# A change to a kernel

A Trainium2 kernel in Tile. Each change is traced through the code before it is run; then its result is given, and at the end why.

## The inputs

From the reference program:

~~~python
kernel_name = 'mk_adj_preln_d1_adj_256_c98efe'
def setup_inputs(seed: int = 0):
    np.random.seed(seed)
    _w = jnp.asarray
    def _rec_inputs():
        import jax
        import jax.numpy as jnp
        _gk = jax.random.key(seed)
        x = 7.22e-05 + 1 * jax.random.normal(jax.random.fold_in(_gk, 1), (32, 512, 256), jnp.float32)
        _w = (1.0 + jnp.arange(512, dtype=jnp.float32)) ** -0.5
        _w = _w / _w.mean()
        _pij = jnp.clip(0.0625 * _w[:, None] * _w[None, :], 0.0, 1.0)
        _a = jax.random.uniform(jax.random.fold_in(_gk, 2), (32, 512, 512)) < _pij
        _a = jnp.logical_or(_a, jnp.swapaxes(_a, -1, -2))
        _a = jnp.logical_or(_a, jnp.eye(512, dtype=bool))
        _af = _a.astype(jnp.float32)
        adj = _af
        return x, adj
    x, adj = _rec_inputs()
    def _L0_gnn_setup():
        import jax, jax.numpy as jnp
        import numpy as np
        from jax import lax
        DIM = 256
        EPS = 1e-05
        def _bn(h, g, b, m, v):
            scale = g / jnp.sqrt(v + EPS)
            return h * scale[None, :, None] + (b - m * scale)[None, :, None]
        def _conv1d(h, w, pad):
            return lax.conv_general_dilated(h, w, window_strides=(1,), padding=[(pad, pad)], dimension_numbers=('NCH', 'OIH', 'NCH'))
        key = jax.random.key(seed)
        ks = jax.random.split(key, 16)
        bs, n, d = (16, 2048, DIM)
        s = 0.05
        return {'x': jax.random.normal(ks[0], (bs, n, d), jnp.float32), 'mask': jnp.ones((bs, n, n), jnp.float32), 'w_se': jax.random.normal(ks[1], (3, d), jnp.float32) * s, 'b_se': jnp.zeros((3,), jnp.float32), 'conv1_w': jax.random.normal(ks[2], (d, d, 1), jnp.float32) * s, 'bn1_g': jnp.ones((d,), jnp.float32), 'bn1_b': jnp.zeros((d,), jnp.float32), 'bn1_m': jnp.zeros((d,), jnp.float32), 'bn1_v': jnp.ones((d,), jnp.float32), 'conv2_w': jax.random.normal(ks[3], (d, d, 17), jnp.float32) * s, 'bn2_g': jnp.ones((d,), jnp.float32), 'bn2_b': jnp.zeros((d,), jnp.float32), 'bn2_m': jnp.zeros((d,), jnp.float32), 'bn2_v': jnp.ones((d,), jnp.float32), 'w_msg': jax.random.normal(ks[4], (d, d), jnp.float32) * s, 'b_msg': jnp.zeros((d,), jnp.float32), 'w_ih': jax.random.normal(ks[5], (3 * d, 2 * d), jnp.float32) * s, 'b_ih': jnp.zeros((3 * d,), jnp.float32), 'w_hh': jax.random.normal(ks[6], (3 * d, d), jnp.float32) * s, 'b_hh': jnp.zeros((3 * d,), jnp.float32)}
    _L0_gnn_all = _L0_gnn_setup()
    _L0_gnn_in = {k: v for k, v in _L0_gnn_all.items() if k in ('w_se', 'b_se', 'conv1_w', 'bn1_g', 'bn1_b', 'bn1_m', 'bn1_v', 'conv2_w', 'bn2_g', 'bn2_b', 'bn2_m', 'bn2_v', 'w_msg', 'b_msg', 'w_ih', 'b_ih', 'w_hh', 'b_hh', )}
    del _L0_gnn_all
    return {
        "x": x,
        "adj": adj,
        "L0_gnn_w_se": _L0_gnn_in["w_se"],
        "L0_gnn_b_se": _L0_gnn_in["b_se"],
        "L0_gnn_conv1_w": _L0_gnn_in["conv1_w"],
        "L0_gnn_bn1_g": _L0_gnn_in["bn1_g"],
        "L0_gnn_bn1_b": _L0_gnn_in["bn1_b"],
        "L0_gnn_bn1_m": _L0_gnn_in["bn1_m"],
        "L0_gnn_bn1_v": _L0_gnn_in["bn1_v"],
        "L0_gnn_conv2_w": _L0_gnn_in["conv2_w"],
        "L0_gnn_bn2_g": _L0_gnn_in["bn2_g"],
        "L0_gnn_bn2_b": _L0_gnn_in["bn2_b"],
        "L0_gnn_bn2_m": _L0_gnn_in["bn2_m"],
        "L0_gnn_bn2_v": _L0_gnn_in["bn2_v"],
        "L0_gnn_w_msg": _L0_gnn_in["w_msg"],
        "L0_gnn_b_msg": _L0_gnn_in["b_msg"],
        "L0_gnn_w_ih": _L0_gnn_in["w_ih"],
        "L0_gnn_b_ih": _L0_gnn_in["b_ih"],
        "L0_gnn_w_hh": _L0_gnn_in["w_hh"],
        "L0_gnn_b_hh": _L0_gnn_in["b_hh"],
    }
~~~

## The kernel

This version passes the check below.

~~~python
from contextlib import ExitStack
import concourse.bass as bass
import concourse.tile as tile
from concourse import mybir
from concourse.masks import make_identity
from concourse._compat import with_exitstack
F32 = mybir.dt.float32
AF = mybir.ActivationFunctionType
ALU = mybir.AluOpType
PSUM = bass.MemoryType.PSUM
P = 128
EPS = 1e-5
TAPS = 17
PAD = 8
_VECS = [
    ("bn1_g", 2), ("bn1_b", 2), ("bn1_m", 2), ("bn1_v", 2),
    ("bn2_g", 2), ("bn2_b", 2), ("bn2_m", 2), ("bn2_v", 2),
    ("b_ih", 6), ("b_hh", 6),
]
_COL = {}
_NCOL = 0
for _n, _w in _VECS:
    _COL[_n] = _NCOL
    _NCOL += _w
from itertools import islice
G = 4
U = 29
Q = 18
STARTS = (0, 116, 251, 386, 522, 657, 792, 928)
NG = len(STARTS) - 1
UG = max(j - i for i, j in zip(STARTS, STARTS[1:]))
PER = (STARTS[-1] - STARTS[1]) / (NG - 1) / U
TURNED = 8
LEAD = 9
ORDER = (3, 0, 4, 2, 1)
GSCALE = (0.5, -0.5, -1.0 / 6.0, 1.0 / 6.0, 1.0)
@with_exitstack
def kernel_body(
    ctx: ExitStack,
    tc: tile.TileContext,
    x: bass.AP,
    adj: bass.AP,
    vecs: bass.AP,
    b_se: bass.AP,
    b_msg: bass.AP,
    w_se: bass.AP,
    w_msg: bass.AP,
    conv1_w: bass.AP,
    conv2_w: bass.AP,
    w_ih: bass.AP,
    w_hh: bass.AP,
    out: bass.AP,
):
    nc = tc.nc
    B, N, D = x.shape
    NT = N // P
    ND = D // P
    NH, NZ, RV = ND * UG, 2 * ND * UG, ND * (UG + 1)
    def sizes(g):
        nu = STARTS[g + 1] - STARTS[g]
        return nu, ND * nu, 2 * ND * nu, ND * (nu + 1)
    const = ctx.enter_context(tc.tile_pool(name="const", bufs=1))
    front = ctx.enter_context(tc.tile_pool(name="front", bufs=2))
    cv = ctx.enter_context(tc.tile_pool(name="cv", bufs=1))
    dram = ctx.enter_context(tc.tile_pool(name="dram", bufs=1, space=bass.MemoryType.DRAM))
    cps = ctx.enter_context(tc.tile_pool(name="cps", bufs=1, space=PSUM))
    bps = ctx.enter_context(tc.tile_pool(name="bps", bufs=1, space=PSUM))
    acc = ctx.enter_context(tc.tile_pool(name="acc", bufs=2, space=PSUM))
    gps = ctx.enter_context(tc.tile_pool(name="gps", bufs=3, space=PSUM))
    ctx.enter_context(tc.manual_schedule())
    late = None
    now = 5.0
    LAG = 0.6
    def elements(t):
        n = 1
        for k in t.shape[1:]:
            n *= k
        return n
    class Engine:
        def __init__(self, engine, fixed, each):
            self.engine, self.fixed, self.each, self.free = engine, fixed, each, 0.0
        def behind(self, other):
            self.free = max(self.free, other.free + 0.1)
        def __getattr__(self, name):
            def issue(*tiles, **more):
                size = max(elements(t) for t in tiles if hasattr(t, "shape"))
                self.free = max(self.free, now) + self.fixed + self.each * size
                getattr(self.engine, name)(*tiles, **more)
            return issue
    dve, act = Engine(nc.vector, 0.12, 0.00108), Engine(nc.scalar, 0.16, 0.0009)
    def matmul(ps, lhsT, rhs, **more):
        nonlocal now
        now += max(0.22, elements(ps) / 600.0)
        nc.tensor.matmul(ps, lhsT, rhs, **more)
    def turn(ps, a):
        nonlocal now
        now += 0.11
        nc.tensor.transpose(ps, a, ident)
    def matmul_sum(ps, pairs):
        for i, (lhsT, rhs) in enumerate(pairs):
            matmul(ps, lhsT, rhs, start=(i == 0), stop=(i == len(pairs) - 1))
    def bank():
        return gps.tile([P, N], F32, name="ps_g")
    LATER = []
    def later(t, f):
        LATER.append((t, f))
        LATER.sort(key=lambda e: e[0])
    def settle():
        while LATER:
            LATER.pop(0)[1]()
    XS, HT, HB, HR, HG, XN, XR = {}, {}, {}, {}, {}, {}, {}
    NORMS, NORM_AT = {}, {}
    ARRIVES = (0.0, 7.0, 11.0, 13.0)
    HD = {b: dram.tile([P, ND, N], F32, name=f"hd{b}") for b in range(B)}
    XD_ = {b: dram.tile([N, D], F32, name=f"xd{b}") for b in range(TURNED, B)}
    CD = {b: dram.tile([P, ND, N], F32, name=f"cd{b}") for b in range(B)}
    ND_ = {(b, d): dram.tile([P, N], F32, name=f"nd{b}_{d}") for b in range(B) for d in range(ND)}
    begun = told = 0
    def fetch(b, xs=None):
        XS[b] = front.tile([P, NT, D], F32, name="x_sb", bufs=2) if xs is None else xs
        step = NT // 2 if b == 0 else NT
        for c in range(0, NT, step):
            nc.sync.dma_start(
                XS[b][:, c : c + step], x[b].rearrange("(c p) d -> p c d", p=P)[:, c : c + step]
            )
    def load(b, xs=None):
        if b not in XS:
            fetch(b, xs)
        NORMS[b] = norm(b)
        NORM_AT[b] = max(now + 7.0, 50.0) if b >= G else ARRIVES[b]
    def load_row(b):
        HR[b] = front.tile([P, ND, N], F32, name="hT", bufs=2)
        nc.sync.dma_start(HR[b], HD[b])
    def load_graph(b):
        if b < B and b not in HG and begun > b:
            HG[b] = front.tile([P, ND, N], F32, name="hTg", bufs=1)
            nc.sync.dma_start(HG[b], HD[b])
    def load_gates(b):
        if b >= B or b in HB:
            return
        HB[b] = late.tile([P, ND, N], F32, name="hTb", bufs=2)
        nc.sync.dma_start(HB[b], HD[b])
    def load_conv(b):
        if b < B and b not in XC and evacuated.get(b, 1e9) <= now:
            XC[b] = late.tile([P, ND, N], F32, name="xconv", bufs=2)
            nc.sync.dma_start(XC[b], CD[b])
    def load_sums(b, d):
        if b < B and (b, d) not in XN:
            XN[b, d] = late.tile([P, N], F32, name="xnb", bufs=2)
            nc.sync.dma_start(XN[b, d], ND_[b, d])
    fetch(0)
    fetch(1)
    vec = const.tile([P, _NCOL], F32)
    nc.sync.dma_start(vec, vecs)
    w1 = const.tile([P, ND, D], F32)
    nc.sync.dma_start(w1, conv1_w)
    prep_ctx = ExitStack()
    prep = prep_ctx.enter_context(tc.tile_pool(name="prep", bufs=1))
    wraw = prep.tile([P, ND, 2, 3, 3, D], F32)
    nc.gpsimd.memset(wraw[:, :, 0, 0, 0, :], 0.0)
    wflat = wraw.rearrange("p i a b c o -> p i (a b c) o")
    wmsg = const.tile([P, ND, D + 3], F32)
    bmsg = const.tile([P, D + 3], F32)
    ident = const.tile([P, P], F32)
    make_identity(nc, ident)
    mhalf = const.tile([P, 4], F32)
    nc.gpsimd.memset(mhalf, -0.5)
    def rsqrt(dst, var):
        n = dst.shape[-1]
        t = front.tile([P, 4], F32, name="veps")
        dve.tensor_scalar(t[:, :n], var, EPS, None, op0=ALU.add)
        nc.gpsimd.tensor_tensor(dst, t[:, :n], mhalf[:, :n], op=ALU.pow)
    def bn_affine(name):
        g, bb, m, v = (vec[:, _COL[f"{name}_{k}"] : _COL[f"{name}_{k}"] + ND] for k in "gbmv")
        sc = const.tile([P, ND], F32, name=f"{name}_scale")
        sh = const.tile([P, ND], F32, name=f"{name}_shift")
        rs = front.tile([P, ND], F32, name="bn_rs")
        rsqrt(rs, v)
        dve.tensor_tensor(sc, g, rs, op=ALU.mult)
        t = front.tile([P, ND], F32, name="bn_t")
        dve.tensor_tensor(t, m, sc, op=ALU.mult)
        dve.tensor_tensor(sh, bb, t, op=ALU.subtract)
        return sc, sh
    h1 = const.tile([P, Q * RV], F32)
    def input_of(g):
        return h1[:, : Q * sizes(g)[3]].rearrange("p (q i v) -> p q i v", q=Q, i=ND)
    def zeros(g):
        at = input_of(g)
        for b in range(B + 1):
            v = U * b - STARTS[g]
            if 0 <= v <= sizes(g)[0]:
                nc.gpsimd.memset(at[:, : Q if v == sizes(g)[0] else LEAD, :, v : v + 1], 0.0)
                if v > 0:
                    nc.gpsimd.memset(at[:, Q - 1 : Q, :, v - 1 : v], 0.0)
    zeros(0)
    class Graphs:
        def __init__(self):
            self.masks, self.asked = {}, 0
            self.aug = front.tile([P, NT, 5], F32, name="aug", bufs=1)
            self.augr = front.tile([P, NT, 4, 32], F32, name="augr", bufs=1)
            self.augl = front.tile([P, NT, 32], F32, name="augl", bufs=1)
            nc.gpsimd.memset(self.aug, 1.0)
            nc.gpsimd.memset(self.augr, 0.0)
            nc.gpsimd.memset(self.augl, -1.0)
            self.left = front.tile([P, P], F32, name="left", bufs=1)
            self.right = front.tile([P, N], F32, name="right", bufs=1)
        def ask(self, more):
            for k in range(self.asked, min(self.asked + more, NT * B)):
                b, c = k // NT, k % NT
                m = self.masks[b, c] = front.tile([P, N], F32, name="m_sb", bufs=4)
                rows = adj[b].rearrange("(k i) m -> i k m", i=32)
                if b < TURNED:
                    nc.sync.dma_start(m, adj[b, c * P : (c + 1) * P, :])
                for g in range(P // 32 if b >= TURNED else 0):
                    at = c * P + 32 * g
                    nc.sync.dma_start(
                        m[32 * g : 32 * g + 32, :].rearrange("i (k j) -> i k j", j=32),
                        rows[:, :, at : at + 32],
                    )
                self.asked = k + 1
    gr = Graphs()
    def norm(b):
        xs = XS[b]
        st = front.tile([P, NT, 6], F32, name="st")
        mv = front.tile([P, NT, 2], F32, name="mv")
        rstd = front.tile([P, NT], F32, name="rstd")
        shift = front.tile([P, NT], F32, name="shift")
        step = NT // 2 if b == 0 else NT
        for c in range(NT):
            dve.bn_stats(st[:, c, :], xs[:, c, :])
            dve.bn_aggr(mv[:, c, :], st[:, c, :])
            if (c + 1) % step == 0:
                rsqrt(rstd[:, c + 1 - step : c + 1], mv[:, c + 1 - step : c + 1, 1])
            if c % 2:
                yield dve.free + 2.0 if c == NT - 1 else 0.0
        for c0 in range(0, NT, step):
            k = slice(c0, c0 + step)
            dve.scalar_tensor_tensor(
                shift[:, k], mv[:, k, 0], -1.0, rstd[:, k], op0=ALU.mult, op1=ALU.mult
            )
            yield dve.free + 0.2
            for c in range(c0, c0 + step):
                act.activation(
                    xs[:, c, :], xs[:, c, :], AF.Identity if b < TURNED else AF.Relu,
                    bias=shift[:, c : c + 1], scale=rstd[:, c : c + 1],
                )
                if c % 2:
                    yield act.free + LAG
    def norm_some(b):
        if now < NORM_AT[b]:
            return False
        NORM_AT[b] = next(NORMS[b], NORM_AT[b])
        if NORMS[b].gi_frame is None:
            del NORMS[b]
        return True
    def norm_t(b, d):
        xn = XS[b]
        if d == 0:
            HT[b] = front.tile([P, ND, N], F32, name="hT", bufs=2)
        ps = bank()
        for c in range(NT):
            turn(ps[:, c * P : (c + 1) * P], xn[:, c, d * P : (d + 1) * P])
        act.activation(HT[b][:, d, :], ps, AF.Relu)
        if d == ND - 1:
            XS.pop(b)
            nc.gpsimd.dma_start(HD[b], HT[b])
    def conv1(g, b, o):
        hT = HT[b] if g == 0 else HR[b]
        v0, at = U * b - STARTS[g], input_of(g)
        first, last = max(0, -v0), min(U, sizes(g)[0] - v0)
        n0 = Q * first - LEAD if first else 0
        n1 = Q * last + LEAD if last < U else N
        ps = bank()
        matmul_sum(
            ps[:, : n1 - n0],
            [(w1[:, i, o * P : (o + 1) * P], hT[:, i, n0:n1]) for i in range(ND)],
        )
        full = N // Q if last == U else last + 1
        parts = [
            (slice(LEAD, Q), first, full - first, Q * first),
            (slice(0, LEAD), max(first, 1), min(last + 1, U) - max(first, 1), Q * max(first, 1) - LEAD),
        ]
        for q, v, k, n in parts:
            src = bass.AP(ps.tensor, ps.offset + n - n0, [ps.ap[0], (1, LEAD), (Q, k)])
            act.activation(
                at[:, q, o, v0 + v : v0 + v + k], src, AF.Relu,
                bias=bn1_sh[:, o : o + 1], scale=bn1_sc[:, o : o + 1],
            )
        if last == U:
            act.activation(
                at[:, LEAD : LEAD + N - Q * full, o, v0 + full], ps[:, Q * full - n0 : n1 - n0],
                AF.Relu, bias=bn1_sh[:, o : o + 1], scale=bn1_sc[:, o : o + 1],
            )
    def fives(src, n, rv, new, again=None):
        flat = src.rearrange("p q e -> p (q e)")
        def get(k, some=n):
            return src[:, k : k + 3 * some - 2 : 3, :]
        def sub(dst, a, b):
            some = n if a < 3 else n - 1
            dve.tensor_tensor(dst[:, :some, :], get(a, some), get(b, some), op=ALU.subtract)
            if a > 2:
                at = [src[:, 3 * n - 3 + b, :], flat[:, (b - 3) * rv + 1 : (b - 2) * rv + 1]]
                dve.tensor_tensor(
                    dst[:, some, :], flat[:, (a - 3) * rv + 1 : (a - 2) * rv + 1], at[b > 2],
                    op=ALU.subtract,
                )
        def less2(dst, a, b):
            dve.scalar_tensor_tensor(dst, a, -2.0, b, op0=ALU.mult, op1=ALU.add)
        d1 = new()
        sub(d1, 3, 1)
        yield d1
        t = new()
        sub(t, 2, 0)
        yield None
        less2(t, t, d1)
        yield t
        if not again:
            t = new()
        sub(t, 4, 2)
        yield None
        less2(t, d1, t)
        yield t
        f2 = new()
        sub(f2, 3, 2)
        yield None
        t = new()
        sub(t, 2, 1)
        yield None
        less2(t, t, f2)
        yield t
        less2(f2, get(1), f2)
        yield f2
    def phases(name, n, rv, bufs):
        t = cv.tile([P, n * RV], F32, name=name, bufs=bufs)
        return t[:, : n * rv].rearrange("p (q e) -> p q e", e=rv)
    def operands(g):
        rv = sizes(g)[3]
        h = h1[:, : Q * rv].rearrange("p (q e) -> p q e", q=Q)
        for x1 in fives(h, 6, rv, lambda: phases("x1", 6, rv, 2), again=True):
            yield None
            if x1 is not None:
                yield from fives(x1, 2, rv, lambda: phases("x2", 2, rv, 6))
    def ends(x2, rv):
        xd = phases("xd", 2, rv, 2)
        d0 = x2[:, 0, :]
        d02 = bass.AP(d0.tensor, d0.offset, [d0.ap[0], (1, 2), (1, rv)])
        dve.tensor_tensor(
            xd, d02, x2[:, 1:2, :].to_broadcast([P, 2, rv]), op=ALU.subtract
        )
        return xd
    WD = [dram.tile([P, 3, ND, D], F32, name=f"wd{n}") for n in range(25)]
    def taps_of(get, new, inplace):
        t = new()
        dve.scalar_tensor_tensor(t, get(1), 2.0, get(0), op0=ALU.mult, op1=ALU.add)
        dve.scalar_tensor_tensor(t, get(2), 4.0, t, op0=ALU.mult, op1=ALU.add)
        yield t
        yield get(0)
        yield get(2)
        t = new()
        dve.tensor_tensor(t, get(0), get(1), op=ALU.subtract)
        dve.tensor_tensor(t, t, get(2), op=ALU.add)
        yield t
        s = t if inplace else new()
        dve.scalar_tensor_tensor(s, get(1), 2.0, t, op0=ALU.mult, op1=ALU.add)
        yield s
    WS, W_AT = [], []
    def new_w():
        return cv.tile([P, 3, ND, D], F32, name="w", bufs=3)
    def weights_first():
        outer = [
            taps_of(
                lambda k, i=i: wraw[:, i, :, :, k, :],
                lambda i=i: prep.tile([P, 2, 3, D], F32, name=f"g{i}", bufs=1),
                True,
            )
            for i in range(ND)
        ]
        for j1 in ORDER:
            g = []
            for o in outer:
                g.append(next(o))
                yield 0.0
            inner = [
                taps_of(
                    lambda k, i=i: g[i][:, :, k, :],
                    lambda i=i: prep.tile([P, 2, D], F32, name=f"gg{i}", bufs=2),
                    False,
                )
                for i in range(ND)
            ]
            for j2 in ORDER:
                gg = []
                for i in range(ND):
                    gg.append(next(inner[i]))
                    yield 0.0
                yield dve.free + 0.1
                w = new_w()
                for i in range(ND):
                    act.activation(
                        w[:, :2, i, :], gg[i], AF.Copy, scale=GSCALE[j1] * GSCALE[j2]
                    )
                nc.scalar.dma_start(WD[len(WS)][:, :2], w[:, :2])
                WS.append(w)
                W_AT.append(act.free + LAG)
                yield 0.0
    def weights_again(m):
        w = new_w()
        k = 2 if m < 50 else 3
        nc.sync.dma_start(w[:, :k], WD[m % 25][:, :k])
        WS.append(w)
        W_AT.append(now + 7.0)
    thirds = set()
    def third_weight(m):
        if m in thirds:
            return
        thirds.add(m)
        w = WS[m]
        dve.tensor_tensor(w[:, 2], w[:, 0], w[:, 1], op=ALU.add)
        later(dve.free + 0.4, lambda: nc.gpsimd.dma_start(WD[m % 25][:, 2], w[:, 2]))
        W_AT[m] = dve.free + LAG
    SUMS = []
    def sum_all():
        while SUMS:
            SUMS.pop(0)()
        settle()
    def summed(g):
        y = None
        _, nh, nz, _ = sizes(g)
        def columns(name, **more):
            return cv.tile([P, NZ], F32, name=name, **more)[:, :nz]
        def add(dst, a, b, op=ALU.add):
            SUMS.append(lambda: dve.tensor_tensor(dst, a, b, op=op))
        def copy(dst, src, scale):
            SUMS.append(lambda: later(
                dve.free + 0.1, lambda: act.activation(dst, src, AF.Copy, scale=scale)
            ))
        def more(dst, a, k, b, op=ALU.add):
            SUMS.append(
                lambda: dve.scalar_tensor_tensor(dst, a, k, b, op0=ALU.mult, op1=op)
            )
        def both(dst, got):
            ps, mid = got
            if mid is None:
                act.activation(dst, ps, AF.Copy)
                return
            dve.tensor_tensor(
                dst.rearrange("p (h n) -> p h n", h=2), ps, mid[:, None, :].to_broadcast([P, 2, nh]),
                op=ALU.add,
            )
        for j1 in ORDER:
            got = yield
            sum_all()
            n3 = columns("n", bufs=2)
            both(n3, got)
            got = yield
            z = cv.tile([P, 3 * NZ], F32, name="z")[:, : 3 * nz].rearrange("p (e n) -> p e n", e=3)
            zends = z[:, 0:3:2, :]
            both(z[:, 0, :], got)
            add(z[:, 0, :], z[:, 0, :], n3)
            got = yield
            both(z[:, 2, :], got)
            more(z[:, 2, :], n3, 4.0, z[:, 2, :])
            got = yield
            n2 = columns("n", bufs=2)
            both(n2, got)
            got = yield
            n1 = z[:, 1, :]
            both(n1, got)
            add(n2, n1, n2, ALU.subtract)
            more(n1, n1, 2.0, n2, ALU.subtract)
            add(zends, zends, n1[:, None, :].to_broadcast([P, 2, nz]))
            more(z[:, 1, :], n3, 2.0, n2)
            if j1 == 3:
                y = cv.tile([P, 9 * NZ], F32, name="y")[:, : 9 * nz].rearrange("p (e f n) -> p e f n", e=3, f=3)
                copy(y[:, :, 0], z, 1.0)
                copy(y[:, :, 1], z, 2.0)
                copy(y[:, :, 2], z, 4.0)
            elif j1 in (0, 4):
                add(y[:, :, j1 // 2], y[:, :, j1 // 2], z)
            else:
                for f in range(3):
                    add(y[:, :, f], y[:, :, f], z, ALU.subtract if (f, j1) == (1, 2) else ALU.add)
        SUMS.append(lambda: EVAC.extend(
            (dve.free + 0.3, y, g, b, o) for b in batches(g) for o in range(ND)
        ))
        yield
    EVAC = []
    def batches(g):
        return range(STARTS[g] // U, (STARTS[g + 1] - 1) // U + 1)
    def evacuate():
        t, y, g, b, o = EVAC[0]
        if now < t or act.free > now + 0.3:
            return False
        EVAC.pop(0)
        nu, nh, _, _ = sizes(g)
        v0 = U * b - STARTS[g]
        first, last = max(0, -v0), min(U, nu - v0)
        c = o * nu + v0 + first
        part = late.tile([P, Q * U], F32, name="part", bufs=3)[:, : Q * (last - first)]
        act.activation(
            part.rearrange("p (u h k) -> p k h u", h=2, k=9),
            y.rearrange("p e f (h n) -> p (e f) h n", h=2)[:, :, :, c : c + last - first],
            AF.Identity, bias=bn2_sh[:, o : o + 1], scale=bn2_sc[:, o : o + 1],
        )
        n0, n1 = Q * first, min(Q * last, N)
        later(act.free + 0.4, lambda: nc.gpsimd.dma_start(CD[b][:, o, n0:n1], part[:, : n1 - n0]))
        if o == ND - 1 and last == U:
            evacuated[b] = act.free + 4.0
        return True
    AHEAD = 3
    XC, evacuated = {}, {}
    X2, X_AT, XD = [], [], {}
    at_product = 0
    freed, made, made_at = -1, 0, 0.0
    def all_operands():
        for g in range(NG):
            yield from operands(g)
    xs = all_operands()
    def operand_some():
        nonlocal freed
        if len(X2) >= min(at_product + 1 + AHEAD, 25 * NG) or len(X2) >= 25 * made:
            return False
        if len(X2) == 25 * (made - 1) and now < made_at:
            return False
        got = next(xs)
        if got is not None:
            X2.append(got)
            X_AT.append(dve.free + LAG)
            if len(X2) % 25 == 21:
                freed = len(X2) // 25
        return True
    prepare, prepare_at = weights_first(), 26.0
    def prepare_some():
        nonlocal prepare_at
        if len(WS) >= 25 or len(WS) >= at_product + 3 or now < prepare_at:
            return False
        prepare_at = next(prepare)
        return True
    def convolution():
        nonlocal at_product
        def product(ps, *terms):
            for o in range(ND):
                matmul_sum(
                    ps[:, o * nu : (o + 1) * nu],
                    [
                        (w[:, k, i, o * P : (o + 1) * P], t[:, at + i * (nu + 1) : at + i * (nu + 1) + nu])
                        for k, t, at in terms
                        for i in range(ND)
                    ],
                )
        done = None
        def hand():
            nonlocal done
            if done is not None:
                got, done = done, None
                sums.send(got)
        for g in range(NG):
            sums = summed(g)
            next(sums)
            nu, nh, nz, rv = sizes(g)
            if g == 0:
                two = cps.tile([P, 2, N], F32, name="ps_c")
            for n in range(25):
                at_product = m = 25 * g + n
                if n == 5:
                    yield lambda: not EVAC
                while 25 <= len(WS) < min(m + 3, 25 * NG):
                    weights_again(len(WS))
                if m == 24:
                    late_pools()
                yield lambda: len(X2) > m and len(WS) > m
                if 25 <= m + 1 < 50 and W_AT[m + 1] <= now:
                    third_weight(m + 1)
                for k in (m, m + 1):
                    if 25 <= k < len(X2) and k not in XD:
                        XD[k] = ends(X2[k], sizes(k // 25)[3])
                        X_AT[k] = dve.free + LAG
                yield max(X_AT[m], W_AT[m])
                if 25 <= m < 50:
                    third_weight(m)
                    yield W_AT[m]
                w, x2 = WS[m], X2[m]
                if g == 0:
                    ps, mid = two[:, n % 2, :nz], None
                    d0, d1, d2 = (x2[:, 0, :], 0), (x2[:, 1, :], 0), (x2[:, 0, :], 1)
                    product(ps[:, :nh], (0, *d0), (1, *d1))
                    hand()
                    yield now
                    product(ps[:, nh:], (0, *d1), (1, *d2))
                else:
                    psb = bps.tile([P, N], F32, name="ps_b")[:, :nh]
                    product(psb, (2, x2[:, 1, :], 0))
                    mid = cv.tile([P, NH], F32, name="mid", bufs=2)[:, :nh]
                    act.activation(mid, psb, AF.Copy)
                    hand()
                    yield now
                    ps = cps.tile([P, 2, N], F32, name="ps_c")[:, :, :nh]
                    for k in range(2):
                        product(ps[:, k, :], (k, XD[m][:, k, :], 0))
                    del XD[m]
                WS[m] = X2[m] = None
                done = ps, mid
                if g > 0:
                    later(now + 0.3, hand)
                at_product = m + 1
                yield now
            hand()
    def late_pools():
        nonlocal late, wih, whh
        prep_ctx.close()
        late = ctx.enter_context(tc.tile_pool(name="late", bufs=1))
        whh = late.tile([P, ND, 3 * D], F32, name="whh")
        wih = late.tile([P, 2 * ND, 3 * D], F32, name="wih")
        nc.sync.dma_start(whh, w_hh)
        nc.sync.dma_start(wih, w_ih)
    wih = whh = None
    def messages(b, msg, c):
        ps = bank()[:, : D + 3]
        matmul_sum(ps, [(HG[b][:, i, c * P : (c + 1) * P], wmsg[:, i, :]) for i in range(ND)])
        dve.tensor_tensor(msg[:, c, :], ps[:, :D], bmsg[:, :D], op=ALU.add)
        dve.tensor_tensor(gr.aug[:, c, :3], ps[:, D:], bmsg[:, D:], op=ALU.add)
        if c % 2:
            m = msg[:, c - 1 : c + 1, :]
            later(dve.free + 0.3, lambda: act.activation(m, m, AF.Relu))
    def factors():
        aug, augl = gr.aug, gr.augl
        sq = front.tile([P, NT, 3], F32, name="sq")
        dve.tensor_tensor(sq, aug[:, :, :3], aug[:, :, :3], op=ALU.mult)
        dve.tensor_reduce(aug[:, :, 4:5], sq, axis=mybir.AxisListType.X, op=ALU.add)
        dve.tensor_scalar(augl[:, :, :3], aug[:, :, :3], 2.0, None, op0=ALU.mult)
        dve.tensor_scalar(augl[:, :, 3:4], aug[:, :, 4:5], -1.0, None, op0=ALU.mult)
        dve.tensor_copy(
            gr.augr[:, :, :, :5], aug[:, :, None, :].to_broadcast([P, NT, 4, 5])
        )
    def factors_t():
        ps = bank()
        turn(ps[:, :P], gr.augl.rearrange("p c k -> p (c k)"))
        act.activation(gr.left, ps[:, :P], AF.Copy)
        ps = bank()
        for c in range(NT):
            turn(ps[:, c * P : (c + 1) * P], gr.augr[:, c].rearrange("p r k -> p (r k)"))
        act.activation(gr.right, ps, AF.Copy)
    def kernel_exp(at):
        nonlocal now
        pss = [bps.tile([P, N], F32, name="ps_b"), bank(), bank(), bank()]
        for c in range(NT):
            k = slice(32 * c, 32 * c + 5)
            nc.tensor.matmul(
                pss[c], gr.left[k, :], gr.right[k, :], start=True, stop=True,
                tile_position=(32 * c, 0),
            )
        now += 1.15
        for c in range(NT):
            act.activation(at[:, c, :], pss[c], AF.Exp)
    def masked(b, at, c):
        if b < TURNED:
            m, ps = gr.masks.pop((b, c)), bank()
            for k in range(NT):
                turn(ps[:, k * P : (k + 1) * P], m[:, k * P : (k + 1) * P])
            part = at[:, :, c * P : (c + 1) * P]
            dve.tensor_tensor(part, ps.rearrange("p (k n) -> p k n", k=NT), part, op=ALU.mult)
            gr.ask(1)
            return
        dve.transpose(gr.right, gr.masks.pop((b, c)))
        dve.tensor_tensor(at[:, c, :], gr.right, at[:, c, :], op=ALU.mult)
        gr.ask(1)
    def gather(b, msg, at, d):
        ps = bank()
        matmul_sum(ps, [(msg[:, c, d * P : (d + 1) * P], at[:, c, :]) for c in range(NT)])
        sums = gr.right if d == 0 else at[:, 0, :]
        act.activation(sums, ps, AF.Copy)
        nc.gpsimd.dma_start(ND_[b, d], sums)
    XB = x.rearrange("b (k i) d -> b i k d", i=32)
    OB = out.rearrange("b (k i) d -> b i k d", i=32)
    def blocks(t, rows, o):
        for g in range(P // 32):
            at = o * P + 32 * g
            nc.sync.dma_start(
                t[32 * g : 32 * g + 32, :].rearrange("i (k j) -> i k j", j=32),
                rows[:, :, at : at + 32],
            )
    def load_res(b, o):
        if b < B and (b, o) not in XR:
            XR[b, o] = late.tile([P, N], F32, name="res", bufs=2)
            blocks(XR[b, o], XB[b], o)
    def begin(b):
        nonlocal begun
        if b >= TURNED:
            yield lambda: b not in NORMS
            xs = XS.pop(b)
            nc.gpsimd.dma_start(XD_[b].rearrange("(c p) d -> p c d", p=P), xs)
            yield now + 7.0
            xb = xs.rearrange("p c d -> p (c d)").rearrange("p (o n) -> p o n", o=ND)
            for o in range(ND):
                blocks(xb[:, o, :], XD_[b].rearrange("(k i) d -> i k d", i=32), o)
            yield now + 8.0
            HT[b] = front.tile([P, ND, N], F32, name="hT", bufs=2)
            for o in range(ND):
                dve.transpose(HT[b][:, o, :], xb[:, o, :])
                if o < ND - 1:
                    yield dve.free
            nc.gpsimd.dma_start(HD[b], HT[b])
            begun = b + 1
            if b + 2 < B:
                load(b + 2)
            return
        if b == 2:
            yield lambda: told > 0
        yield lambda: b not in NORMS
        yield NORM_AT[b]
        for d in range(ND):
            norm_t(b, d)
            if d == ND - 1:
                begun = b + 1
                if b < 2 or b >= G:
                    load(b + (G if b < 2 else 2))
            yield now
    def rows(g, b):
        nonlocal made, made_at
        for o in range(ND):
            conv1(g, b, o)
            if o == ND - 1 and b == batches(g)[-1]:
                made, made_at = g + 1, act.free + LAG
            yield now
        HT.pop(b, None)
    def graph(b):
        nonlocal told
        yield lambda: begun > b
        if b == 0:
            HG[0] = HT[0]
            yield act.free + LAG
        elif b not in HG:
            load_graph(b)
            yield now + 9.0
        msg = front.tile([P, NT, D], F32, name="msg", bufs=1)
        for c in range(NT):
            messages(b, msg, c)
            yield now
        told = b + 1
        factors()
        load_graph(b + 1)
        yield dve.free + LAG
        factors_t()
        yield act.free + LAG
        at = front.tile([P, NT, N], F32, name="at", bufs=1)
        kernel_exp(at)
        yield act.free + 0.3
        for n in range(NT):
            masked(b, at, n)
            if n < NT - 1:
                yield dve.free - 0.2
        settle()
        yield dve.free + LAG
        for d in range(ND):
            gather(b, msg, at, d)
            yield now
    def gates(b):
        load_gates(b)
        load_sums(b, 0)
        load_sums(b, 1)
        hT = HB[b]
        parts = []
        x_in = []
        def cols(o, g):
            return slice(g * D + o * P, g * D + (o + 1) * P)
        def products(ps, o, g, first, last, of, then=None):
            sources = ((whh, 0), (wih, 0), (wih, ND))
            for k in range(first, last):
                w, at = sources[k]
                for i in range(ND):
                    matmul(
                        ps, w[:, at + i, cols(o, g)], hT[:, i, :] if k == 0 else x_in[2 * k - 2 + i],
                        start=(k == of[0] and i == 0), stop=(k == of[1] and i == ND - 1),
                    )
                if k == last - 1 and then is not None:
                    then()
                yield now
        def residual():
            xconv = XC.pop(b)
            dve.tensor_tensor(xconv, xconv, hT, op=ALU.add)
            yield dve.free + 0.3
            act.activation(xconv, xconv, AF.Relu)
            x_in.extend([xconv[:, i, :] for i in range(ND)] + [XN[b, d] for d in range(ND)])
        def mix_next(r, z, o, s):
            act.activation(
                r[:, s], r[:, s], AF.Tanh,
                bias=vec[:, _COL["b_ih"] + 2 * ND + o : _COL["b_ih"] + 2 * ND + o + 1],
            )
            later(act.free + 0.3, lambda: mix_last(r, z, o, s))
        def mix_last(r, z, o, s):
            if s.start == 0:
                parts.append(late.tile([P, N], F32, name="o_sb"))
            t = parts[-1]
            dve.tensor_tensor(t[:, s], hT[:, o, s], r[:, s], op=ALU.subtract)
            dve.tensor_tensor(t[:, s], z[:, s], t[:, s], op=ALU.mult)
            dve.tensor_tensor(r[:, s], r[:, s], t[:, s], op=ALU.add)
            later(dve.free, lambda: leave(r, t, o, s))
        def leave(r, t, o, s):
            dve.transpose(t[:, s], r[:, s])
            y = XR[b, o]
            dve.tensor_tensor(y[:, s], t[:, s], y[:, s], op=ALU.add)
            later(dve.free + 0.4, lambda: store(y, o, s))
        def store(y, o, s):
            for g in range(P // 32):
                at = slice(32 * g, 32 * g + 32)
                queue = nc.gpsimd if s.stop - s.start == N else nc.scalar if g % 2 else nc.sync
                queue.dma_start(
                    OB[b][:, s.start // 32 : s.stop // 32, o * P + 32 * g : o * P + 32 * g + 32],
                    y[at, s].rearrange("i (k j) -> i k j", j=32),
                )
            if s.stop == N:
                del XR[b, o]
        for o in range(ND):
            r = z = None
            def reset():
                nonlocal r
                settle()
                if b == o == 0:
                    load_res(b, o)
                r = late.tile([P, N], F32, name="r", bufs=2)
                act.activation(r, ps_r, AF.Sigmoid, bias=brz[:, o : o + 1])
            def reset_hidden():
                dve.scalar_tensor_tensor(
                    r, ps_h, vec[:, _COL["b_hh"] + 2 * ND + o : _COL["b_hh"] + 2 * ND + o + 1], r,
                    op0=ALU.add, op1=ALU.mult,
                )
            def update():
                nonlocal z
                load_res(b + o, 1 - o)
                z = late.tile([P, N], F32, name="z")
                act.activation(z, ps_z, AF.Sigmoid, bias=brz[:, ND + o : ND + o + 1])
            def mix(s=slice(0, N)):
                dve.tensor_tensor(r[:, s], ps_n[:, s], r[:, s], op=ALU.add)
                later(dve.free + 0.3, lambda r=r, z=z, o=o: mix_next(r, z, o, s))
                if o == ND - 1:
                    load_sums(b + 1, 0)
                    load_sums(b + 1, 1)
            ps_r = acc.tile([P, N], F32, name="ps_acc")
            if o == 0:
                if b not in XC:
                    yield lambda: b in evacuated
                    yield evacuated[b]
                    load_conv(b)
                    yield now + 7.0
                yield from residual()
                yield from products(ps_r, o, 0, 0, 1, (0, 2))
                yield act.free + LAG
            else:
                yield from products(ps_r, o, 0, 0, 1, (0, 2))
            yield from products(ps_r, o, 0, 1, 3, (0, 2), reset)
            ps_h = acc.tile([P, N], F32, name="ps_acc")
            yield from products(ps_h, o, 2, 0, 1, (0, 0), reset_hidden)
            ps_z = acc.tile([P, N], F32, name="ps_acc")
            yield from products(ps_z, o, 1, 0, 3, (0, 2), update)
            if o == 0:
                load_gates(b + 1)
            else:
                load_conv(b + 1)
            ps_n = acc.tile([P, N], F32, name="ps_acc")
            if b < B - 1 or o < ND - 1:
                yield from products(ps_n, o, 2, 1, 3, (1, 2), mix)
                continue
            for h in range(2):
                s = slice(h * N // 2, (h + 1) * N // 2)
                if h > 0:
                    ps_n = acc.tile([P, N], F32, name="ps_acc")
                for j in range(2 * ND):
                    matmul(
                        ps_n[:, s], wih[:, j, cols(o, 2)], x_in[j][:, s],
                        start=(j == 0), stop=(j == 2 * ND - 1),
                    )
                mix(s)
                yield now
            settle()
    turn_of = 0
    def sum_some():
        if not SUMS:
            return False
        SUMS.pop(0)()
        return True
    def norm_ahead(early=0.45):
        for b in list(NORMS)[:2]:
            if (b < G or clock["conv"] >= (b - G) / PER - early) and norm_some(b):
                return True
        return False
    def background():
        nonlocal turn_of
        if norm_ahead(0.25):
            return True
        near = at_product + 2
        first = [(len(WS), prepare_some), (len(X2), operand_some)]
        for n, some in sorted(first, key=lambda e: e[0]):
            if n < near and some():
                return True
        if sum_some():
            return True
        for _ in range(3):
            turn_of += 1
            if (operand_some, norm_ahead, prepare_some)[turn_of % 3]():
                return True
        return False
    def fill():
        while LATER and LATER[0][0] <= now:
            LATER.pop(0)[1]()
        if EVAC:
            evacuate()
        while dve.free < now + 1.5 and background():
            pass
    def all_graphs():
        for b in range(B):
            yield from graph(b)
    def all_begins():
        for b in range(G, B):
            yield lambda: b in XS and not rows_wait
            yield from begin(b)
    rows_wait = False
    def all_rows():
        nonlocal rows_wait
        for b in range(G):
            yield from begin(b)
            yield act.free + LAG
            yield from rows(0, b)
        for g in range(1, NG):
            for b in batches(g):
                yield lambda: freed >= g - 1 and begun > b
                if b == batches(g)[0]:
                    zeros(g)
                rows_wait = True
                load_row(b)
                yield now + 8.0
                yield from rows(g, b)
                rows_wait = False
    def all_gates():
        yield lambda: late is not None
        for b in range(B):
            yield from gates(b)
    streams = {
        "rows": (all_rows(), 1e9, -2.0),
        "begins": (all_begins(), 1.05 * PER, -0.15),
        "graphs": (all_graphs(), 12.25 * PER, 0.0),
        "conv": (convolution(), 80.0, 0.0),
        "gates": (all_gates(), 31.25 * PER, 1.25),
    }
    clock = {name: at for name, (_, _, at) in streams.items()}
    ready = {name: 0.0 for name in streams}
    hold = {name: None for name in streams}
    load(0)
    while 0 in NORMS:
        NORM_AT[0] = next(NORMS[0], -1.0)
        if NORM_AT[0] < 0.0:
            del NORMS[0]
    bn1_sc, bn1_sh = bn_affine("bn1")
    bn2_sc, bn2_sh = bn_affine("bn2")
    brz = const.tile([P, 2 * ND], F32)
    dve.tensor_tensor(
        brz, vec[:, _COL["b_ih"] : _COL["b_ih"] + 2 * ND], vec[:, _COL["b_hh"] : _COL["b_hh"] + 2 * ND],
        op=ALU.add,
    )
    NORM_AT[0] = act.free + LAG
    load(1)
    spare = cv.tile([P, 9 * NZ], F32, name="y")
    for b in (2, 3):
        at = (b - 2) * NT * D
        load(b, spare[:, at : at + NT * D].rearrange("p (c d) -> p c d", d=D))
    nc.sync.dma_start(wmsg[:, :, :D], w_msg)
    nc.sync.dma_start(wmsg[:, :, D:], w_se)
    nc.sync.dma_start(bmsg[:, :D], b_msg.to_broadcast([P, D]))
    nc.sync.dma_start(bmsg[:, D:], b_se.rearrange("k o -> o k").to_broadcast([P, 3]))
    for c in range(ND):
        for k0, k1 in ((0, 9), (9, TAPS)):
            nc.sync.dma_start(wflat[:, c, k0 + 1 : k1 + 1, :], conv2_w[:, c, k0:k1, :])
    gr.ask(4)
    while streams:
        names = [k for k in streams if hold[k] is None or hold[k]()]
        able = [k for k in names if ready[k] <= now]
        if not able:
            now += 0.25
            assert now < 1e4
            fill()
            continue
        name = min(able, key=lambda k: clock[k])
        hold[name], began = None, now
        got = next(streams[name][0], None)
        if got is None:
            del streams[name]
        elif callable(got):
            hold[name] = got
        else:
            ready[name] = got
        if name == "conv":
            clock[name] = at_product / 25 - max(0, at_product - 25 * (NG - 1)) * 0.004
        elif got is not None:
            clock[name] += (now - began) / streams[name][1]
        fill()
_OUT = ((32, 512, 256), "float32")
_L = "L0_gnn_"
def _rows(a):
    import numpy as _np
    a = _np.asarray(a)
    return _np.ascontiguousarray(a.reshape((-1, P) + a.shape[1:]).swapaxes(0, 1))
def kernel(**inputs):
    import numpy as _np
    import concourse.bacc as _bacc
    import concourse.tile as _tile
    from concourse import mybir as _mybir
    from concourse.bass_utils import run_bass_kernel_spmd as _run
    given = {k: _np.asarray(v) for k, v in inputs.items()}
    par = {k[len(_L):]: v for k, v in given.items() if k.startswith(_L)}
    sent = {
        "x": given["x"],
        "adj": given["adj"],
        "vecs": _np.concatenate([par[n].reshape(-1, P).T for n, _ in _VECS], axis=1),
        "b_se": par["b_se"].reshape(3, 1),
        "b_msg": par["b_msg"].reshape(1, -1),
        "w_se": _rows(par["w_se"].T),
        "w_msg": _rows(par["w_msg"].T),
        "conv1_w": _rows(par["conv1_w"][:, :, 0].T),
        "conv2_w": _rows(par["conv2_w"].transpose(1, 2, 0)),
        "w_ih": _rows(par["w_ih"].T),
        "w_hh": _rows(par["w_hh"].T),
    }
    nc = _bacc.Bacc("TRN2", target_bir_lowering=False, num_devices=1)
    arrays, args = {}, []
    for name, a in sent.items():
        a = _np.ascontiguousarray(a)
        arrays[f"in_{name}_dram"] = a
        args.append(nc.dram_tensor(f"in_{name}_dram", a.shape, _mybir.dt.from_np(a.dtype), kind="ExternalInput").ap())
    shape, dtype = _OUT
    args.append(nc.dram_tensor("out_0_dram", shape, _mybir.dt.from_np(_np.dtype(dtype)), kind="ExternalOutput").ap())
    with _tile.TileContext(nc) as tc:
        kernel_body(tc, *args)
    r = _run(nc, [arrays], core_ids=[0])
    return r.results[0]["out_0_dram"]
~~~

## The check

Each version is built for the chip and then run in the instruction-level simulator with its race detector on. The run must end, and the outputs must be finite and agree with the reference within bounds. A version can fail by a data race, a semaphore race, a deadlock, NaN or inf, wrong values, a read of memory that it has not written, or a refusal by the build. The simulator fills memory that was never written with NaN and refuses most reads of bytes that still belong to an earlier tile. Tile gives a tile its slot at its first write; tiles of one tag take their slots in the order in which the code first writes them, while other ready work may be reordered; a deadlock over slots is found when the kernel is built.

## Change 1, to the kernel above

~~~diff
--- before.py
+++ after.py
@@ -144,6 +144,16 @@
         if b < B and b not in XC and evacuated.get(b, 1e9) <= now:
             XC[b] = late.tile([P, ND, N], F32, name="xconv", bufs=2)
             nc.sync.dma_start(XC[b], CD[b])
+            XC_AT[b] = now + 7.0
+    def residual(b):
+        if b not in XC or b in RES or now < XC_AT[b]:
+            return
+        dve.tensor_tensor(XC[b], XC[b], HB[b], op=ALU.add)
+        RES[b] = 1e9
+        def relu():
+            act.activation(XC[b], XC[b], AF.Relu)
+            RES[b] = act.free + LAG
+        later(dve.free + 0.3, relu)
     def load_sums(b, d):
         if b < B and (b, d) not in XN:
             XN[b, d] = late.tile([P, N], F32, name="xnb", bufs=2)
@@ -419,12 +429,14 @@
         later(dve.free + 0.4, lambda: nc.gpsimd.dma_start(WD[m % 25][:, 2], w[:, 2]))
         W_AT[m] = dve.free + LAG
     SUMS = []
-    def sum_all():
-        while SUMS:
+    summed_to = 0
+    def sum_all(to=1e9):
+        nonlocal summed_to
+        while SUMS and summed_to < to:
+            summed_to += 1
             SUMS.pop(0)()
-        settle()
     def summed(g):
-        y = None
+        y, read = None, 0
         _, nh, nz, _ = sizes(g)
         def columns(name, **more):
             return cv.tile([P, NZ], F32, name=name, **more)[:, :nz]
@@ -449,10 +461,12 @@
             )
         for j1 in ORDER:
             got = yield
-            sum_all()
+            sum_all(read)
             n3 = columns("n", bufs=2)
             both(n3, got)
             got = yield
+            sum_all()
+            settle()
             z = cv.tile([P, 3 * NZ], F32, name="z")[:, : 3 * nz].rearrange("p (e n) -> p e n", e=3)
             zends = z[:, 0:3:2, :]
             both(z[:, 0, :], got)
@@ -470,6 +484,7 @@
             more(n1, n1, 2.0, n2, ALU.subtract)
             add(zends, zends, n1[:, None, :].to_broadcast([P, 2, nz]))
             more(z[:, 1, :], n3, 2.0, n2)
+            read = summed_to + len(SUMS)
             if j1 == 3:
                 y = cv.tile([P, 9 * NZ], F32, name="y")[:, : 9 * nz].rearrange("p (e f n) -> p e f n", e=3, f=3)
                 copy(y[:, :, 0], z, 1.0)
@@ -508,7 +523,7 @@
             evacuated[b] = act.free + 4.0
         return True
     AHEAD = 3
-    XC, evacuated = {}, {}
+    XC, XC_AT, RES, evacuated = {}, {}, {}, {}
     X2, X_AT, XD = [], [], {}
     at_product = 0
     freed, made, made_at = -1, 0, 0.0
@@ -775,12 +790,6 @@
                 if k == last - 1 and then is not None:
                     then()
                 yield now
-        def residual():
-            xconv = XC.pop(b)
-            dve.tensor_tensor(xconv, xconv, hT, op=ALU.add)
-            yield dve.free + 0.3
-            act.activation(xconv, xconv, AF.Relu)
-            x_in.extend([xconv[:, i, :] for i in range(ND)] + [XN[b, d] for d in range(ND)])
         def mix_next(r, z, o, s):
             act.activation(
                 r[:, s], r[:, s], AF.Tanh,
@@ -841,10 +850,12 @@
                     yield lambda: b in evacuated
                     yield evacuated[b]
                     load_conv(b)
-                    yield now + 7.0
-                yield from residual()
+                yield XC_AT[b]
+                residual(b)
                 yield from products(ps_r, o, 0, 0, 1, (0, 2))
-                yield act.free + LAG
+                yield lambda: RES[b] < 1e9
+                yield RES[b]
+                x_in.extend([XC[b][:, i, :] for i in range(ND)] + [XN[b, d] for d in range(ND)])
             else:
                 yield from products(ps_r, o, 0, 0, 1, (0, 2))
             yield from products(ps_r, o, 0, 1, 3, (0, 2), reset)
@@ -854,8 +865,9 @@
             yield from products(ps_z, o, 1, 0, 3, (0, 2), update)
             if o == 0:
                 load_gates(b + 1)
+                load_conv(b + 1)
             else:
-                load_conv(b + 1)
+                residual(b + 1)
             ps_n = acc.tile([P, N], F32, name="ps_acc")
             if b < B - 1 or o < ND - 1:
                 yield from products(ps_n, o, 2, 1, 3, (1, 2), mix)
@@ -876,7 +888,7 @@
     def sum_some():
         if not SUMS:
             return False
-        SUMS.pop(0)()
+        sum_all(summed_to + 1)
         return True
     def norm_ahead(early=0.45):
         for b in list(NORMS)[:2]:
@@ -939,7 +951,7 @@
         "begins": (all_begins(), 1.05 * PER, -0.15),
         "graphs": (all_graphs(), 12.25 * PER, 0.0),
         "conv": (convolution(), 80.0, 0.0),
-        "gates": (all_gates(), 31.25 * PER, 1.25),
+        "gates": (all_gates(), 31.25 * PER, 1.5),
     }
     clock = {name: at for name, (_, _, at) in streams.items()}
     ready = {name: 0.0 for name in streams}
~~~

### Trace

1. Hunks in order.
- `load_conv` records `XC_AT[b] = now + 7.0`. A top-level `residual(b)` adds `HB[b]` into `XC[b]` on VectorE and defers the Relu. It touches tags `xconv` and `hTb`, both bufs=2.
- `sum_all(to)` gains the counter `summed_to` and loses `settle()`. `summed` gains `read`.
- The first product of each `j1` flushes only to `read`. The full flush and `settle()` move to the second product. Tags: `n` (2), `z` (1), `y` (1).
- `read = summed_to + len(SUMS)` is set after the last reader of `n2`.
- New dicts `XC_AT` and `RES`.
- The inner `residual` is removed, and with it `XC.pop(b)`.
- `gates`, o == 0: yields on `XC_AT[b]` and `RES[b]`, and `x_in` is filled later.
- `load_conv(b + 1)` moves to o == 0, and `residual(b + 1)` runs at o == 1.
- `sum_some` goes through `sum_all`.
- The starting clock of "gates" goes from 1.25 to 1.5.

2. Counter. `sum_some` calls `sum_all(summed_to + 1)`, which pops exactly one entry and counts it. No other line pops `SUMS`. `summed_to` is therefore the absolute number popped, and `read` is an absolute index. At a new group `read = 0`, so the first `sum_all(read)` pops nothing.

3. Tag `n` inside a group. Each `j1` allocates `n3` then `n2`, 10 tiles a group, so with bufs=2 each tile waits on the one two before it. `n3` of trip k needs `n3` of trip k−1 released. Its readers are `add(z[:, 0, :], z[:, 0, :], n3)`, `more(z[:, 2, :], n3, 4.0, ...)` and `more(z[:, 1, :], n3, 2.0, n2)`. All three lie below `read`, so they are issued before the new write. `n2` of trip k is allocated after the full `sum_all()`, which has issued every reader of the earlier `n2`.

4. Tag `z`. The new `z` is allocated after `sum_all(); settle()`, so the adds into `y` and the deferred `copy(y..., z)` activations are traced before its first write.

5. Tag `n` across groups. Can `both(n3, got)` of group g+1 precede a reader of the last `n3` of group g? The final `hand()` of group g appends five entries: `add(n2,...)`, `more(n1,...)`, `add(zends,...)`, `more(z[:, 1, :], n3, 2.0, n2)` and, after three `y` adds, the EVAC entry. The fourth entry reads the last `n3`. With `read = 0`, nothing forces it out. For g+1 ≥ 1, `mid` is set, so `both` is `dve.tensor_tensor`. The new `n3` takes the slot of the old `n3`. If that reader is still in `SUMS`, the write stands ahead of it in the VectorE program. The Trainium skill, "PSUM — Partial Sum Buffer", states that the VectorE queue is strict FIFO. If `tc.manual_schedule()` keeps traced order, that would be a slot cycle. Whether it occurs depends on how far `fill` has drained `SUMS`.

6. Trace of the boundary. For g > 0, `later(now + 0.3, hand)` is queued, `yield now` follows, and on resumption the loop's closing `hand()` runs. It runs at once in the same step that starts n = 0 of the next group. That step yields `lambda: len(X2) > m and len(WS) > m`, and `fill` runs. Next come `ends` and `yield max(X_AT[m], W_AT[m])`, with another `fill`. Then `product(psb, ...)` issues 4 matmuls of 135 columns at 0.225 each, about 0.9, and yields. Then 8 more matmuls take about 1.8, followed by `later(now + 0.3, hand)`. The first hand to the new generator comes at least 3.0 after the entries were appended, with about five or more `fill` calls between.

7. Drain rate. `fill` runs `background()` while `dve.free < now + 1.5`. The window is therefore about 4.5 units of VectorE time. The costs at nz = 540 are 0.12 + 0.00108·540 = 0.70 for the narrow entries and 1.29 for `zends` (1080 elements). Entries that may still be queued from products 21 and 22 should have drained during products 23 and 24. `both(n1)` costs 0.70. Reaching the fourth entry needs the starts of entries 1 to 4, with 0.70 + 0.70 + 0.70 + 1.29 = 3.4 ahead of it. That fits in 4.5 only when little else takes VectorE: `ends` (0.71), norms, urgent operands, masks of the graph stream and gate mixes all compete. The margin is thin.

8. Other streams widen the window, since their matmuls advance `now` while "conv" is not the lowest clock. A gate product step is 2 × 0.85, and such steps interleave in groups 1 to 6. They also add VectorE work. There are six boundaries. At the 0→1 boundary `third_weight` costs 0.67 extra, and it adds a `yield W_AT[m]` that lengthens the window. The printed lines do not guarantee the drain at every boundary, and the outcome cannot be worked out by hand.

9. EVAC guard. `yield lambda: not EVAC` at n == 5 must see the previous group's entries. The second hand of the new group runs the full `sum_all()` by n = 2, which extends EVAC before n == 5. The new `y` is first written by copies appended at the fifth hand. These could come before the n == 5 hold ends, since `later(now + 0.3, hand)` fires from `fill`. That path is untouched by the diff, but EVAC may be filled up to one product later, so the evacuations have slightly less time. `evacuate` issues one entry per `fill`, up to 12 entries a group. Normally `sum_some` extends EVAC earlier than the forced flush, which leaves this a smaller risk of the same kind.

10. Tag `xconv`. `load_conv(b + 1)` at o == 0 of batch b takes the slot of `XC[b − 1]`. Its last readers, the `ps_n` products of o == 1 of batch b−1, were traced in `gates(b − 1)`. `XC[b]` stays live in the other slot, so two slots suffice. Without the pop, `b not in XC` still blocks any second load.

11. `residual(b + 1)` reads `HB[b + 1]`, which `load_gates(b + 1)` loaded at o == 0. For b = 0, `load_gates(0)` opens `gates`. For b = 31, `32 not in XC` returns early.

12. Is the residual always applied, and once only? In `gates(b)`, `XC[b]` exists, because `yield evacuated[b]` makes `evacuated[b] <= now`. `yield XC_AT[b]` makes `now >= XC_AT[b]`, so `residual(b)` passes its guard unless `b in RES`. `RES[b]` is therefore always defined for the hold. The Relu fires from `fill`, which also runs in the idle branch. `x_in` is filled only after `RES[b] < 1e9`, and the product before it uses k == 0, which reads `hT` alone. The Relu is traced before any matmul reads `XC[b]`.

13. `CD[b]` is read only once `evacuated[b] = act.free + 4.0` has passed, and the stores were deferred by only 0.4. The removed `settle()` in `sum_all` returns one product later. `leave` and `store` are also settled in `reset()`, before `r` is reallocated. No pool grows, and the operands are SBUF tiles on VectorE and ScalarE.

14. Weighing. No fault is certain. The riskiest access is the first `n3` write of a new group, against `more(z[:, 1, :], n3, 2.0, n2)`. It is closed only if `sum_some` in `fill` drains that entry in the window of steps 6 to 8. If it does not, a slot deadlock at build would come first. The window is at least 3.0 plus the 1.5 lookahead, and the other streams stretch it, so a pass is somewhat more likely than the deadlock.

Verdict before the run: it passes the check (chance of passing: 62 in 100).

### Result

The version deadlocked.

~~~text
DeadlockException: Deadlock detected!
Tile n_9443 (needed by I-9444, InstTensorTensor from kernel.py::88) is waiting for a slot of tag 'n' (without tag= or offset=, a tile's tag is its name) of pool 'cv' (bufs=2); all of that tag's slots are held by n_9051, n_9293.
Tile ps_c_9486 (needed by I-9487, InstMatmult from kernel.py::94) is waiting for a slot of tag 'ps_c' (without tag= or offset=, a tile's tag is its name) of pool 'cps' (bufs=1); all of that tag's slots are held by ps_c_9430.
Tile x_sb_9470 (needed by I-9471, InstDMACopy from kernel.py::123) is waiting for a slot of tag 'x_sb' (without tag= or offset=, a tile's tag is its name) of pool 'front' (bufs=2); all of that tag's slots are held by x_sb_8633, x_sb_9031.
If the tiles on a line above must be live at the same time, raise bufs= for their tag or give some of them another tag.
  line 1042, in kernel: with _tile.TileContext(nc) as tc:
~~~

## Trying a fix

Step 5 found it. `n_9443` (I-9444) is a group's first `n3`; `n_9051` and `n_9293` are the previous group's last `n3` and `n2`, whose readers stay in `SUMS` under `read = 0`. Each group must start with `read` past all queued entries.

~~~diff
--- before.py
+++ after.py
@@ -437,5 +437,5 @@
             SUMS.pop(0)()
     def summed(g):
-        y, read = None, 0
+        y, read = None, summed_to + len(SUMS)
         _, nh, nz, _ = sizes(g)
         def columns(name, **more):
~~~

The closing `hand()` precedes `next(sums)`, so `read` then covers every old entry, and `sum_all(read)` issues them before the new `n3` is written. EVAC is filled by the first hand, as before the change. Inside a group the shorter flush stays. The last trip has no deferred copies, so the missing `settle()` matters little there. What remains is a shifted order: evacuations against the new `y`, or the earlier `xconv` loads, could expose another slot cycle. Chance of passing: 84 in 100.

The patched version passed the check.

The run confirms that flushing before a group's first `n3` write cures the deadlock; it was not run on a chip. The cause's "must start with `read` past all queued entries" is too strong: the fourth entry suffices. So the patch adds more order than needed: it also forces out three `y` adds and the EVAC entry, giving up the short flush at six boundaries. The hold on `EVAC` at n == 5 still comes after the fifth product, whose `hand` may queue copies into the new `y`.

## Why change 1 failed

The slot limit comes from the code and the message. Strict FIFO order on VectorE comes from the Trainium skill, "PSUM — Partial Sum Buffer". Under `tc.manual_schedule()`, an instruction whose write needs a slot must not be traced ahead of the slot's last reader on the same queue. The deadlock also bears out step 5's condition that `tc.manual_schedule()` keeps the traced order. Before the change, the unconditional `sum_all()` ahead of `n3` protected these lines at every boundary.

On a chip. The build stops while the instructions are being ordered, so no program exists and nothing reaches a chip.

The trace in hindsight. Step 5 named this cycle; steps 7 and 14 discounted it. Step 7 said "The window is therefore about 4.5 units of VectorE time", assuming `dve.free` starts at `now`. But `while dve.free < now + 1.5 and background()` refills that lookahead whenever work is ready, so it is likely already spent at the boundary. Leaving aside waits and the other streams' steps, about 2.7 to 3.0 remains (2.7 of matmuls, and step 6's last 0.3 only if no `settle()` fires `hand` sooner), against 3.4, plus 0.71 per `ends`, with `norm_ahead(0.25)` and near operands served before `sum_some`. One miss in six boundaries suffices, so a deadlock was the likelier forecast. Step 14 repeats the same error in "at least 3.0 plus the 1.5 lookahead".

Step 5's "five entries" are eight: four, three `y` adds, the EVAC entry.

Step 9's risk on `y` is not in the message, and the patched version did not meet it. That version fills `EVAC` by the first hand of a group, so its pass does not show whether the later filling of the failing version would have been safe.

To carry over. When a full flush of deferred instructions before a tile's first write becomes a flush up to a mark, check the mark's value at every boundary where it is re-initialised. If, under `tc.manual_schedule()`, the last reader of the tag's slots is then issued only by a timing-driven drain on the writer's engine, count the lookahead as already spent and expect a slot deadlock wherever the drain can fall short.
